# A change to a kernel

A Trainium2 kernel in Tile for eight cores. Each change is traced through the code before it is run; then its result is given, and at the end why.

## The inputs

From the reference program:

~~~python
kernel_name = 'mk_hybrid_d1_jaxref_r8_787530'
~~~

The reference program's inputs, by name, type and shape, before any split over the cores:

~~~text
L0_attn_a_x: bfloat16 [8, 256, 128]
L0_attn_a_w_qkv: bfloat16 [3072, 128]
L0_attn_a_w_out: bfloat16 [128, 1024]
L0_attn_a_rel_bias: bfloat16 [255, 16]
L0_attn_b_w_kv_down: bfloat16 [128, 128]
L0_attn_b_w_kv_up: bfloat16 [128, 2048]
L0_attn_b_w_q: bfloat16 [128, 1024]
L0_attn_b_w_out: bfloat16 [1024, 128]
L0_ffn_Wr: bfloat16 [128, 8]
L0_ffn_br: bfloat16 [8]
L0_ffn_ln_g: bfloat16 [128]
L0_ffn_ln_b: bfloat16 [128]
L0_ffn_W1: bfloat16 [8, 128, 512]
L0_ffn_b1: bfloat16 [8, 512]
L0_ffn_W2: bfloat16 [8, 512, 128]
L0_ffn_b2: bfloat16 [8, 128]
~~~

## The kernel

This version passes the check below.

~~~python
import concourse.bass as bass
from concourse import mybir
from concourse.masks import make_identity
F32 = mybir.dt.float32
BF16 = mybir.dt.bfloat16
U32 = mybir.dt.uint32
ALU = mybir.AluOpType
AF = mybir.ActivationFunctionType
AX = mybir.AxisListType
EPS = 1e-5
SUM_LO, SUM_HI = 1e-15, 1e25
BIAS_LO, BIAS_HI = 1e-13, 1e13
def input_shard_spec():
    return {"L0_attn_a_x": (("core_a", "core_b", "hbm"), None, None)}
def kernel(tc, ins, outs):
    nc = tc.nc
    out = outs[0]
    with tc.sbuf_pool(name="const", bufs=1) as cp, tc.sbuf_pool(name="work", bufs=2) as wp, tc.psum_pool(
        name="big", bufs=4
    ) as pb, tc.psum_pool(name="small", bufs=2) as ps, tc.tile_pool(name="dram", bufs=1, space=bass.MemoryType.DRAM) as dp:
        nc.scalar.preload_act_table_set("natural_log_exp_and_others")
        warm = cp.tile([128, 512], BF16, name="warm")
        nc.vector.memset(warm[:], 0.0)
        xb = cp.tile([128, 2, 128], BF16, name="xb")
        nc.sync.dma_start(out=xb[:], in_=ins["L0_attn_a_x"][0].rearrange("(t p) c -> p t c", p=128))
        rb = ins["L0_attn_a_rel_bias"][:, :]
        rbs = cp.tile([128, 2, 16], BF16, name="rbs")
        nc.scalar.dma_start(out=rbs[:], in_=bass.AP(rb.tensor, rb.offset, [[16, 128], [127 * 16, 2], [1, 16]]))
        wqkv = cp.tile([128, 3, 8, 128], BF16, name="wqkv")
        wsrc = ins["L0_attn_a_w_qkv"][:, :].rearrange("(d s hh h) c -> hh d s h c", s=3, hh=2, h=8)
        for hh in range(2):
            nc.sync.dma_start(out=wqkv[hh * 64 : hh * 64 + 64, 0:2], in_=wsrc[hh][:, 0:2])
        for hh in range(2):
            nc.sync.dma_start(out=wqkv[hh * 64 : hh * 64 + 64, 2:3], in_=wsrc[hh][:, 2:3])
        ident = cp.tile([128, 128], BF16, name="ident")
        make_identity(nc, ident[:])
        va = cp.tile([128, 2, 16, 65], BF16, name="va")
        nc.gpsimd.memset(va[:, :, :, 64:65], 1.0)
        b1 = cp.tile([128, 512], BF16, name="b1")
        nc.gpsimd.memset(b1[:], 0.0)
        b1l = cp.tile([128, 512], BF16, name="b1l")
        nc.gpsimd.memset(b1l[:], 0.0)
        b2 = cp.tile([128, 128], BF16, name="b2")
        nc.gpsimd.memset(b2[:], 0.0)
        bsel = cp.tile([128, 255], BF16, name="bsel")
        nc.gpsimd.memset(bsel[:], 0.0)
        epst = cp.tile([128, 2], F32, name="epst")
        nc.vector.memset(epst[:, 0:1], EPS)
        nc.vector.memset(epst[:, 1:2], EPS * EPS)
        iota = cp.tile([128, 8], F32, name="iota")
        nc.gpsimd.iota(iota[:], pattern=[[1, 8]], base=0, channel_multiplier=0, allow_small_or_imprecise_dtypes=True)
        ohp = [cp.tile([128, 128], BF16, name=f"ohp{t}") for t in range(2)]
        for t in range(2):
            nc.gpsimd.memset(ohp[t][:], 0.0)
        cmask = cp.tile([128, 128], BF16, name="cmask")
        nc.gpsimd.memset(cmask[:], 0.0)
        nc.gpsimd.affine_select(
            out=cmask[:], in_=cmask[:], pattern=[[1, 128]], compare_op=ALU.is_ge, fill=-1e30, base=0, channel_multiplier=-1
        )
        vb = cp.tile([128, 2, 16, 65], BF16, name="vb")
        nc.gpsimd.memset(vb[:, :, :, 64:65], 1.0)
        flip8 = cp.tile([128, 128], BF16, name="flip8")
        nc.gpsimd.memset(flip8[:], 0.0)
        nc.gpsimd.affine_select(
            out=flip8[:], in_=flip8[:], pattern=[[1, 128]], compare_op=ALU.not_equal, fill=8.0, base=-127, channel_multiplier=1
        )
        eb = cp.tile([16, 383], BF16, name="eb")
        nc.vector.memset(eb[:], 1.0)
        ones = cp.tile([128, 128], BF16, name="ones")
        nc.gpsimd.memset(ones[:], 1.0)
        hk = cp.tile([128, 16, 256], BF16, name="hk")
        pad = dp.tile([16, 383], BF16, name="pad")
        woa = cp.tile([128, 1024], BF16, name="woa")
        w1 = cp.tile([128, 8, 512], BF16, name="w1")
        def load_w1(g):
            es = slice(4 * g, 4 * g + 4)
            return nc.sync.dma_start(out=w1[:, es], in_=ins["L0_ffn_W1"][es, :, :].rearrange("e d f -> d e f"))
        def bias_factors():
            p = ps.tile([16, 2, 128], BF16, tag="s1", name="rbp")
            for a in range(2):
                turned = nc.tensor.transpose(p[:, a, :], rbs[:, a, :], ident[:])
            nrow = cp.tile([16, 1], F32, name="nrow")
            nc.vector.tensor_scalar(nrow[:], p[:, 1, 127:128], -1.0, None, ALU.mult)
            nc.scalar.activation(eb[:, 0:128], p[:, 0, :], AF.Exp, bias=nrow[:])
            nc.scalar.activation(eb[:, 128:254], p[:, 1, 1:127], AF.Exp, bias=nrow[:])
            with tc.issue_after(nc.sync.dma_start(out=pad[:, :], in_=eb[:]).ins):
                load_w1(0)
            pa = pad[:, :]
            for h0 in (0, 4):
                for hh in range(2):
                    hs = hh * 8 + h0
                    last = nc.sync.dma_start(
                        out=hk[:, hs : hs + 4, :],
                        in_=bass.AP(pa.tensor, pa.offset + hs * 383, [[1, 128], [383, 4], [1, 256]]),
                    )
            return last, turned
        def load_rest():
            nc.sync.dma_start(out=bsel[:, 127:128], in_=ins["L0_ffn_ln_b"][:].unsqueeze(1))
            nc.sync.dma_start(out=b1l[0:8, :], in_=ins["L0_ffn_b1"][:, :])
            nc.sync.dma_start(out=wr[:], in_=ins["L0_ffn_Wr"][:, :])
            brs = ins["L0_ffn_br"][:]
            nc.sync.dma_start(out=br[:], in_=bass.AP(brs.tensor, brs.offset, [[0, 128], [1, 8]]))
            nc.sync.dma_start(out=gb[:], in_=ins["L0_ffn_ln_g"][:].unsqueeze(1))
            nc.sync.dma_start(out=b2[0:8, :], in_=ins["L0_ffn_b2"][:, :])
            nc.sync.dma_start(out=w2[:], in_=ins["L0_ffn_W2"][:, :, :].rearrange("e (p k) d -> p e k d", k=4))
            nc.sync.dma_start(out=wkd[:], in_=ins["L0_attn_b_w_kv_down"][:, :])
            nc.sync.dma_start(out=wku[:], in_=ins["L0_attn_b_w_kv_up"][:, :])
            nc.sync.dma_start(out=wqb[:], in_=ins["L0_attn_b_w_q"][:, :])
            nc.sync.dma_start(out=wob[:], in_=ins["L0_attn_b_w_out"][:, :].rearrange("(k p) c -> p k c", k=8))
        wr = cp.tile([128, 8], BF16, name="wr")
        br = cp.tile([128, 8], BF16, name="br")
        gb = cp.tile([128, 1], BF16, name="gb")
        w2 = cp.tile([128, 8, 4, 128], BF16, name="w2")
        wkd = cp.tile([128, 128], BF16, name="wkd")
        wku = cp.tile([128, 2048], BF16, name="wku")
        wqb = cp.tile([128, 1024], BF16, name="wqb")
        wob = cp.tile([128, 8, 128], BF16, name="wob")
        wps = ps.tile([128, 512], F32, tag="s0", name="wps")
        for _ in range(5):
            nc.tensor.matmul(wps[:], warm[:, 0:128], warm[:], start=True, stop=True)
        last, turned = bias_factors()
        with tc.issue_after(last.ins):
            load_w1(1)
            nc.sync.dma_start(out=woa[:], in_=ins["L0_attn_a_w_out"][:, :])
            load_rest()
        with tc.issue_after(turned.ins):
            for _ in range(4):
                nc.tensor.matmul(wps[:], warm[:, 0:128], warm[:], start=True, stop=True)
        gbf = cp.tile([128, 1], F32, name="gbf")
        nc.gpsimd.tensor_copy(gbf[:], gb[:])
        brf = cp.tile([128, 8], F32, name="brf")
        nc.gpsimd.tensor_copy(brf[:], br[:])
        def rstd(v, t, n, scale):
            ln = wp.tile([128, 2], F32, tag=f"ln{t}", name="ln")
            nc.scalar.activation(ln[:, 0:1], v, AF.Ln, scale=scale, bias=epst[:, 0:1])
            if n > 1:
                nc.scalar.activation(ln[:, 1:2], v, AF.Ln, scale=scale * (1.0 + EPS), bias=epst[:, 1:2])
            r = wp.tile([128, 2], F32, tag=f"r{t}", name="r")
            nc.scalar.activation(r[:, 0:n], ln[:, 0:n], AF.Exp, scale=-0.5)
            return r
        def squares(x, t, bias):
            sq = wp.tile([128, 128], BF16, tag=f"sq{t}", name="sq")
            ss = wp.tile([128, 1], F32, tag=f"ss{t}", name="ss")
            nc.scalar.activation(sq[:], x, AF.Square, bias=bias, accum_out=ss[:])
            return ss
        def to_T(z, t, dst):
            p = ps.tile([128, 128], BF16, tag=f"s{t}", name="zp")
            nc.tensor.transpose(p[:], z[:], ident[:])
            nc.vector.tensor_copy(dst, p[:])
        def ln_first(x, t, dst):
            st = wp.tile([128, 6], F32, tag=f"st{t}", name="st")
            nc.vector.bn_stats(st[:], x[:, t, :])
            mv = wp.tile([128, 2], F32, tag=f"mv{t}", name="mv")
            nc.vector.bn_aggr(mv[:], st[:])
            r = rstd(mv[:, 1:2], t, 1, 1.0)
            z = wp.tile([128, 128], BF16, tag=f"z{t}", name="z")
            nc.vector.tensor_scalar(z[:], x[:, t, :], mv[:, 0:1], r[:, 0:1], ALU.subtract, ALU.mult)
            to_T(z, t, dst)
        def ln_T(x, t, dst):
            nm = wp.tile([128, 1], F32, tag=f"nm{t}", name="nm")
            nc.vector.tensor_scalar(nm[:], rowsum[x.name][:, t : t + 1], -1.0 / 128, None, ALU.mult)
            ss = squares(x[:, t, :], t, nm[:])
            r = rstd(ss[:], t, 1, 1.0 / 128)
            z = wp.tile([128, 128], BF16, tag=f"z{t}", name="z")
            nc.vector.tensor_scalar(z[:], x[:, t, :], nm[:], r[:, 0:1], ALU.add, ALU.mult)
            to_T(z, t, dst)
        xanT = cp.tile([128, 256], BF16, name="xanT")
        for t in range(2):
            ln_first(xb, t, xanT[:, t * 128 : t * 128 + 128])
        wT = cp.tile([128, 3, 8, 128], BF16, name="wT")
        def weights_T(s):
            for g in range(2):
                p = pb.tile([128, 4, 128], BF16, tag="b", name="wtp")
                for h in range(4):
                    nc.tensor.transpose(p[:, h, :], wqkv[:, s, g * 4 + h, :], ident[:])
                (nc.scalar.copy if g else nc.vector.tensor_copy)(wT[:, s, g * 4 : g * 4 + 4], p[:])
        weights_T(0)
        weights_T(1)
        woT = cp.tile([128, 8, 128], BF16, name="woT")
        def prep_wo():
            for g in range(2):
                p = ps.tile([128, 4, 128], BF16, tag="s1", name="wop")
                for k in range(4):
                    c = (g * 4 + k) * 128
                    nc.tensor.transpose(p[:, k, :], woa[:, c : c + 128], ident[:])
                (nc.scalar.copy if g else nc.vector.tensor_copy)(woT[:, g * 4 : g * 4 + 4], p[:])
        def backward(ap):
            return bass.AP(ap.tensor, ap.offset + 127, [*ap.ap[:-1], [-1, 128]])
        def out_T(On, OT, g, t, split):
            p = ps.tile([128, 4, 128], BF16, tag=f"s{t}", name="otp")
            ks = [2 * g, 2 * g + 1, 2 * g + 4, 2 * g + 5] if split else range(4 * g, 4 * g + 4)
            for i, k in enumerate(ks):
                nc.tensor.transpose(p[:, i, :], On[:, 2 * k : 2 * k + 2, :].rearrange("p a b -> p (a b)"), ident[:])
            if split:
                dst = OT[:].rearrange("p (u k) c -> p u k c", u=2)[:, :, 2 * g : 2 * g + 2]
                src = backward(p[:]) if split == "back" else p[:]
                nc.vector.tensor_copy(dst, src.rearrange("p (u k) c -> p u k c", u=2))
            else:
                nc.vector.tensor_copy(OT[:, g * 4 : g * 4 + 4], p[:])
        def attn_out(OT, woX, xin, xout, t):
            y = ps.tile([128, 128], F32, tag=f"s{t}", name="yp")
            for k in range(8):
                nc.tensor.matmul(y[:], OT[:, k, :], woX[:, k, :], start=(k == 0), stop=(k == 7))
            return nc.vector.scalar_tensor_tensor(
                xout[:, t, :], y[:], 1.0, xin[:, t, :], ALU.mult, ALU.add, accum_out=rowsum[xout.name][:, t : t + 1]
            )
        def norm_group(op, dst, inv):
            n = op.shape[1]
            iv = inv.rearrange("p (a h) -> p a h", h=2)
            nc.vector.reciprocal(iv, op[:, :, :, 64])
            nc.vector.tensor_tensor(dst, op[:, :, :, 0:64], iv.unsqueeze(3).to_broadcast([128, n, 2, 64]), ALU.mult)
        def safe_rows(sp, n, w):
            mx = wp.tile([128, n], F32, tag="smx", name="smx")
            nm = wp.tile([128, n], F32, tag="snm", name="snm")
            pr = wp.tile([128, n, 256], BF16, tag="spr", name="spr")
            for k in range(n):
                nc.vector.tensor_reduce(mx[:, k : k + 1], sp[k][:, 0:w], AX.X, ALU.max)
            nc.vector.tensor_scalar(nm[:], mx[:], -0.125, None, ALU.mult)
            for k in range(n):
                nc.scalar.activation(pr[:, k, 0:w], sp[k][:, 0:w], AF.Exp, bias=nm[:, k : k + 1], scale=0.125)
            tp = ps.tile([128, n, 2, 128], BF16, tag="s0", name="stp")
            for k in range(n):
                for jb in range(w // 128):
                    nc.tensor.transpose(tp[:, k, jb, :], pr[:, k, jb * 128 : jb * 128 + 128], ident[:])
            pt = wp.tile([128, n, 2, 128], BF16, tag="spt", name="spt")
            nc.vector.tensor_copy(pt[:, :, 0 : w // 128], tp[:, :, 0 : w // 128])
            return pt
        def bias_a(pt, hh, h0, t):
            hs = hh * 8 + h0
            eng = nc.gpsimd if hh and (not t or h0 < 2 * 3) else nc.vector
            if t:
                pv = pt[:].rearrange("p a b i -> p a (b i)")
                eng.tensor_tensor(pv, pv, hk[:, hs : hs + 2, :], ALU.mult)
            else:
                eng.tensor_tensor(pt[:, :, 0], pt[:, :, 0], hk[:, hs : hs + 2, 128:256], ALU.mult)
        def rows_bias_a(sp, hh, h, t):
            hr = hraw[0][:]
            if t:
                nc.tensor.matmul(sp[:, 0:256], flip8[:], hr[:, :, hh * 8 + h], start=True, stop=False)
            else:
                nc.tensor.matmul(sp[:, 0:128], flip8[:], hr[:, 128:256, hh * 8 + h], start=True, stop=False)
                bias = bass.AP(hr.tensor, hr.offset + hh * 8 + h + 255 * 16, [hr.ap[0], [0, 128]])
                nc.tensor.matmul(sp[:, 128:256], flip8[:], bias, start=False, stop=False)
        hraw = []
        def load_raw_bias():
            hr = cp.tile([128, 256, 16], BF16, name="hr")
            praw = dp.tile([383, 16], BF16, name="praw")
            nc.sync.dma_start(out=praw[0:255, :], in_=rb)
            nc.sync.dma_start(out=praw[255:383, :], in_=rb[254:255, :].to_broadcast([128, 16]))
            pa = praw[:, :]
            src = bass.AP(pa.tensor, pa.offset, [[16, 128], [1, 256 * 16]])
            nc.sync.dma_start(out=hr[:].rearrange("p m h -> p (m h)"), in_=src)
            hraw.append(hr)
        def mask_b(sp, t):
            w = sp.shape[1]
            nc.tensor.matmul(
                sp[:, :, t, :], ident[:], cmask[:].unsqueeze(1).to_broadcast([128, w, 128]), start=True, stop=False
            )
        def rows_mask_b(sp, hh, h, t):
            nc.tensor.matmul(sp[:, t * 128 : t * 128 + 128], cmask[:], ident[:], start=True, stop=False)
        def attend(q, k, v, nb, add, weigh, rows_add, t, inv, split, safe=False):
            OT = wp.tile([128, 8, 128], BF16, tag=f"OT{t}", name="OT")
            On = wp.tile([128, 16, 64], BF16, tag=f"On{t}", name="On")
            back = split == "back"
            Ov = On[:].rearrange("p (hh h) d -> p h hh d", hh=2) if split else On[:].rearrange("p (h hh) d -> p h hh d", hh=2)
            for h in range(8) if safe else ():
                sp = [pb.tile([128, 256], F32, tag="b", name="ssp") for _ in range(2)]
                for hh in range(2):
                    r = slice(hh * 64, hh * 64 + 64)
                    rows_add(sp[hh], hh, h, t)
                    for jb in range(nb):
                        blk = sp[hh][:, jb * 128 : jb * 128 + 128]
                        nc.tensor.matmul(blk, q(t)[r, h, :], k(jb)[r, h, :], start=False, stop=(jb == nb - 1))
                pt = safe_rows(sp, 2, nb * 128)
                op = ps.tile([128, 1, 2, 65], F32, tag="s1", name="sop")
                for hh in range(2):
                    for jb in range(nb):
                        nc.tensor.matmul(
                            op[:, 0, hh, :], pt[:, hh, jb], v[:, jb, h * 2 + hh, :], start=(jb == 0), stop=(jb == nb - 1)
                        )
                norm_group(op, Ov[:, h : h + 1], inv[:, h * 2 : h * 2 + 2])
                if h % 4 == 3:
                    out_T(On, OT, h // 4, t, split)
            w = 4 // nb
            for g in () if safe else range(8 // w):
                sp = [pb.tile([128, w, nb, 128], F32, tag="b", name="sp") for _ in range(2)]
                if add:
                    for hh in range(2):
                        add(sp[hh], t)
                for a in range(w):
                    for jb in range(nb):
                        for hh in range(2):
                            r = slice(hh * 64, hh * 64 + 64)
                            nc.tensor.matmul(
                                sp[hh][:, a, jb, :],
                                k(jb)[r, g * w + a, :],
                                backward(q(t)[r, g * w + a, :]) if back else q(t)[r, g * w + a, :],
                                start=(a == 0 and jb == 0 and not add),
                                stop=(a == w - 1 and jb == nb - 1),
                            )
                pt = [wp.tile([128, w, nb, 128], BF16, tag=f"PT{t}{hh}", name="PT") for hh in range(2)]
                for hh in range(2):
                    nc.scalar.activation(pt[hh][:], sp[hh][:], AF.Exp, scale=0.125)
                    if weigh:
                        weigh(pt[hh], hh, g * w, t)
                for a0 in range(0, w, 2):
                    op = ps.tile([128, 2, 2, 65], F32, tag=f"s{t}", name="op")
                    for a in range(2):
                        for hh in range(2):
                            for jb in range(nb):
                                nc.tensor.matmul(
                                    op[:, a, hh, :],
                                    pt[hh][:, a0 + a, jb, :],
                                    v[:, jb, (g * w + a0 + a) * 2 + hh, :],
                                    start=(jb == 0),
                                    stop=(jb == nb - 1),
                                )
                    h0 = g * w + a0
                    norm_group(op, Ov[:, h0 : h0 + 2], inv[:, h0 * 2 : h0 * 2 + 4])
                if (g * w + w) % 4 == 0:
                    out_T(On, OT, (g * w + w) // 4 - 1, t, split)
            return OT
        aqT = cp.tile([128, 8, 256], BF16, name="aqT")
        akT = cp.tile([128, 8, 256], BF16, name="akT")
        inv = cp.tile([128, 2, 2, 16], F32, name="inv")
        def attn_a_proj(xnT):
            for hp in range(4):
                for s, dst in ((0, aqT), (1, akT)):
                    p = pb.tile([128, 2, 256], F32, tag="b", name="qkp")
                    for j in range(2):
                        nc.tensor.matmul(p[:, j, :], wT[:, s, hp * 2 + j, :], xnT[:], start=True, stop=True)
                    (nc.vector.tensor_copy if s else nc.scalar.copy)(dst[:, hp * 2 : hp * 2 + 2, :], p[:])
            weights_T(2)
            for g in range(2):
                for t in range(2):
                    p = ps.tile([128, 8, 64], F32, tag=f"s{t}", name="vp")
                    nc.tensor.matmul(
                        p[:].rearrange("p a b -> p (a b)"),
                        xnT[:, t * 128 : t * 128 + 128],
                        wT[:, 2, g * 4 : g * 4 + 4, :].rearrange("p a b -> p (a b)"),
                        start=True,
                        stop=True,
                    )
                    (nc.scalar.copy if t else nc.vector.tensor_copy)(va[:, t, g * 8 : g * 8 + 8, 0:64], p[:])
        def attn_a(xin, xout, t, safe=False, prep=None):
            OT = attend(
                lambda t: aqT[:, :, t * 128 : t * 128 + 128],
                lambda t: akT[:, :, t * 128 : t * 128 + 128],
                va, 2, None, bias_a, rows_bias_a, t, inv[:, 0, t], "rows" if safe else "back", safe,
            )
            if prep:
                prep()
            return attn_out(OT, woT, xin, xout, t)
        bqT = [cp.tile([128, 8, 128], BF16, name=f"bqT{t}") for t in range(2)]
        bkT = [cp.tile([128, 8, 128], BF16, name=f"bkT{t}") for t in range(2)]
        def attn_b_proj(xin, t):
            xnT = wp.tile([128, 128], BF16, tag=f"bxnT{t}", name="xnT")
            ln_T(xin, t, xnT[:])
            p = ps.tile([128, 128], F32, tag=f"s{t}", name="lp")
            nc.tensor.matmul(p[:], wkd[:], xnT[:], start=True, stop=True)
            latT = wp.tile([128, 128], BF16, tag=f"latT{t}", name="latT")
            nc.vector.tensor_copy(latT[:], p[:])
            for dst, w, src, eng in ((bqT, wqb, xnT, nc.scalar.copy), (bkT, wku, latT, nc.vector.tensor_copy)):
                for g in range(2):
                    p = ps.tile([128, 4, 128], F32, tag=f"s{t}", name="qkp")
                    for j in range(4):
                        k = g * 4 + j
                        nc.tensor.matmul(p[:, j, :], w[:, k * 128 : k * 128 + 128], src[:], start=True, stop=True)
                    eng(dst[t][:, g * 4 : g * 4 + 4, :], p[:])
            for g in range(2):
                p = ps.tile([128, 8, 64], F32, tag=f"s{t}", name="vp")
                nc.tensor.matmul(
                    p[:].rearrange("p a b -> p (a b)"),
                    latT[:],
                    wku[:, 1024 + g * 512 : 1024 + g * 512 + 512],
                    start=True,
                    stop=True,
                )
                (nc.scalar.copy if g else nc.vector.tensor_copy)(vb[:, t, g * 8 : g * 8 + 8, 0:64], p[:])
        def attn_b(xin, xout, t, safe=False):
            OT = attend(lambda t: bqT[t], lambda t: bkT[t], vb, t + 1, mask_b, None, rows_mask_b, t, inv[:, 1, t], None, safe)
            return attn_out(OT, wob, xin, xout, t)
        def ffn_route(xin, t):
            z = wp.tile([128, 128], BF16, tag=f"z{t}", name="z")
            total = rowsum[xin.name][:, t : t + 1].to_broadcast([128, 128])
            nc.vector.scalar_tensor_tensor(z[:], total, -1.0 / 128, xin[:, t, :], ALU.mult, ALU.add)
            zT = wp.tile([128, 128], BF16, tag=f"zT{t}", name="zT")
            to_T(z, t, zT[:])
            r = rstd(squares(z[:], t, 0.0)[:], t, 2, 1.0 / 128)
            lp = ps.tile([128, 8], F32, tag=f"s{t}", name="lgp")
            nc.tensor.matmul(lp[:], zT[:], wr[:], start=True, stop=True)
            lg = wp.tile([128, 8], F32, tag=f"lg{t}", name="lg")
            nc.vector.scalar_tensor_tensor(lg[:], lp[:], r[:, 0:1], brf[:], ALU.mult, ALU.add)
            mx = wp.tile([128, 8], F32, tag=f"mx{t}", name="mx")
            nc.vector.max(mx[:], lg[:])
            ix = wp.tile([128, 8], U32, tag=f"ix{t}", name="ix")
            nc.vector.max_index(ix[:], mx[:], lg[:])
            ohr = wp.tile([128, 8], BF16, tag=f"ohr{t}", name="ohr")
            nc.vector.scalar_tensor_tensor(
                ohr[:], iota[:], ix[:, 0:1], r[:, 1:2].to_broadcast([128, 8]), ALU.is_equal, ALU.mult
            )
            xnT = wp.tile([128, 128], BF16, tag=f"fxnT{t}", name="fxnT")
            if xin.name == x3.name:
                nc.vector.tensor_scalar(xnT[:], zT[:], gbf[:, 0:1], None, ALU.mult)
            else:
                nc.scalar.activation(xnT[:], zT[:], AF.Copy, scale=gbf[:, 0:1])
            xm = wp.tile([128, 8, 128], BF16, tag=f"xm{t}", name="xm")
            for g in range(2):
                mp = ps.tile([128, 4, 128], BF16, tag=f"s{t}", name="mp")
                for e in range(4):
                    nc.tensor.transpose(mp[:, e, :], ohr[:, g * 4 + e : g * 4 + e + 1].to_broadcast([128, 128]), ident[:])
                nc.vector.tensor_tensor(
                    xm[:, g * 4 : g * 4 + 4, :], mp[:], xnT[:].unsqueeze(1).to_broadcast([128, 4, 128]), ALU.mult
                )
            oh = ohp[t]
            nc.vector.tensor_scalar(oh[:, 0:8], iota[:], ix[:, 0:1], None, ALU.is_equal)
            ohf = wp.tile([128, 8], F32, tag=f"ohf{t}", name="ohf")
            nc.vector.tensor_scalar(ohf[:], iota[:], ix[:, 0:1], None, ALU.is_equal)
            p = ps.tile([128, 128], BF16, tag=f"s{t}", name="ohp")
            nc.tensor.transpose(p[:], oh[:], ident[:])
            ohT = wp.tile([128, 128], BF16, tag=f"ohT{t}", name="ohT")
            nc.vector.tensor_copy(ohT[:], p[:])
            ld = wp.tile([128, 8], F32, tag=f"ld{t}", name="ld")
            nc.vector.tensor_scalar(ld[:], lg[:], mx[:, 0:1], None, ALU.subtract)
            le = wp.tile([128, 8], F32, tag=f"le{t}", name="le")
            gs = wp.tile([128, 1], F32, tag=f"gs{t}", name="gs")
            nc.scalar.activation(le[:], ld[:], AF.Exp, accum_out=gs[:])
            gate = wp.tile([128, 1], F32, tag=f"gate{t}", name="gate")
            nc.vector.reciprocal(gate[:], gs[:])
            return xm, ohT, oh, ohf, gate
        def ffn_mlp(xin, xout, t, routed, last=False):
            xm, ohT, oh, ohf, gate = routed
            hT = wp.tile([128, 4, 128], BF16, tag=f"hT{t}", name="hT")
            for k0 in (0, 2):
                hp = ps.tile([128, 2, 128], F32, tag=f"s{t}", name="hp")
                for e0 in (0, 4):
                    for k in range(2):
                        for e in range(e0, e0 + 4):
                            nc.tensor.matmul(
                                hp[:, k, :],
                                w1[:, e, :].rearrange("d (p k) -> d p k", k=4)[:, :, k0 + k],
                                xm[:, e, :],
                                start=(e == 0 and k == 0),
                                stop=False,
                            )
                for k in range(2):
                    nc.tensor.matmul(
                        hp[:, k, :],
                        b1[:].rearrange("e (p k) -> e p k", k=4)[:, :, k0 + k],
                        ohT[:],
                        start=False,
                        stop=(k == 1),
                    )
                nc.scalar.activation(hT[:, k0 : k0 + 2], hp[:], AF.Relu)
            zm = wp.tile([128, 8, 128], BF16, tag=f"zm{t}", name="zm")
            for e0, n, act in ((0, 4, False), (4, 2, True), (6, 2, False)) if last and t else ((0, 4, True), (4, 4, False)):
                zp = pb.tile([128, n, 128], F32, tag="b", name="z2p")
                for k in range(4):
                    nc.tensor.matmul(zp[:], hT[:, k, :], w2[:, e0 : e0 + n, k, :], start=(k == 0), stop=(k == 3))
                if act:
                    for e in range(n):
                        nc.scalar.activation(zm[:, e0 + e, :], zp[:, e, :], AF.Copy, scale=ohf[:, e0 + e : e0 + e + 1])
                else:
                    nc.vector.tensor_tensor(
                        zm[:, e0 : e0 + n, :], zp[:], oh[:, e0 : e0 + n].unsqueeze(2).to_broadcast([128, n, 128]), ALU.mult
                    )
            yp = ps.tile([128, 128], F32, tag=f"s{t}", name="yp")
            nc.tensor.matmul(yp[:], ohT[:], b2[:], start=True, stop=False)
            for e in range(8):
                nc.tensor.matmul(yp[:], ident[:], zm[:, e, :], start=False, stop=(e == 7))
            acc = None if last else rowsum[xout.name][:, t : t + 1]
            nc.vector.scalar_tensor_tensor(
                xout[t][:, 0:128] if last else xout[:, t, :], yp[:], gate[:, 0:1], xin[:, t, :], ALU.mult, ALU.add, accum_out=acc
            )
        x1 = cp.tile([128, 2, 128], F32, name="x1")
        x2 = cp.tile([128, 2, 128], F32, name="x2")
        x3 = cp.tile([128, 2, 128], F32, name="x3")
        mine = [cp.tile([128, 136 - 8 * t], BF16, name=f"mine{t}") for t in range(2)]
        nc.gpsimd.memset(mine[0][:, 128:136], 0.0)
        every = [cp.tile([128, 8, 136 - 8 * t], BF16, name=f"every{t}") for t in range(2)]
        def count_bad():
            cl = wp.tile([128, 64], F32, tag="cl", name="cl")
            rows = inv[:].rearrange("p k t h -> p (k t h)")
            nc.vector.tensor_scalar(cl[:], rows, 1.0 / SUM_HI, 1.0 / SUM_LO, ALU.max, ALU.min)
            bad = wp.tile([128, 65], BF16, tag="bad", name="bad")
            nc.gpsimd.memset(bad[:], 0.0)
            nc.vector.tensor_tensor(bad[:, 0:64], cl[:], rows, ALU.not_equal)
            cb = wp.tile([16, 254], BF16, tag="cb", name="cb")
            nc.vector.tensor_scalar(cb[:], eb[:, 129:383], BIAS_LO, BIAS_HI, ALU.max, ALU.min)
            nc.vector.tensor_tensor(cb[:], cb[:], eb[:, 129:383], ALU.not_equal)
            nc.vector.tensor_reduce(bad[0:16, 64:65], cb[:], AX.X, ALU.max)
            bc = pb.tile([128, 65], F32, tag="b", name="bc")
            nc.tensor.matmul(bc[:], ones[:], bad[:], start=True, stop=True)
            nc.vector.tensor_reduce(mine[0][:, 128:129], bc[:], AX.X, ALU.max)
        def gather(t):
            with tc.collective(replica_groups=[list(range(8))], shared_outs=[every[t][:]], sems=1) as cc:
                (recv,) = cc.sems
                cc.remote_dma_broadcast_einops(every[t][:], mine[t][:], remote_sem=recv, repeat="R p c -> S p R c")
                cc.wait_inc(recv, 16, acquire=[every[t][:]])
            nc.sync.dma_start(
                out=out[:, t * 128 : t * 128 + 128, :].rearrange("r p c -> p r c"), in_=every[t][:, :, 0:128]
            )
        def b1_shift():
            bp = pb.tile([128, 512], F32, tag="b", name="bp")
            nc.tensor.matmul(bp[:], ident[:], b1l[:], start=True, stop=False)
            for e in range(8):
                nc.tensor.matmul(bp[:], bsel[:, 127 - e : 255 - e], w1[:, e, :], start=False, stop=(e == 7))
            nc.scalar.copy(b1[0:8, :], bp[0:8, :])
        rowsum = {x.name: cp.tile([128, 2], F32, name=f"rowsum{i}") for i, x in enumerate((x1, x2, x3))}
        attn_a_proj(xanT)
        attn_a(xb, x1, 0, prep=prep_wo)
        r0 = ffn_route(x1, 0)
        late = attn_a(xb, x1, 1, prep=b1_shift)
        r1 = ffn_route(x1, 1)
        ffn_mlp(x1, x2, 0, r0)
        attn_b_proj(x2, 0)
        ffn_mlp(x1, x2, 1, r1)
        attn_b_proj(x2, 1)
        attn_b(x2, x3, 0)
        r0 = ffn_route(x3, 0)
        attn_b(x2, x3, 1)
        r1 = ffn_route(x3, 1)
        with tc.issue_after(late.ins):
            count_bad()
        ffn_mlp(x3, mine, 0, r0, True)
        gather(0)
        ffn_mlp(x3, mine, 1, r1, True)
        flag = cp.tile([128, 1], mybir.dt.int32, name="flag")
        nc.vector.tensor_reduce(flag[:], every[0][:, :, 128], AX.X, ALU.max)
        gather(1)
        redo = nc.values_load(flag[0:1, 0:1], min_val=0, max_val=128 * 65)
        with tc.If(redo > 0, preferred_fallthrough_block=False):
            load_raw_bias()
            for t in range(2):
                attn_a(xb, x1, t, safe=True)
            for t in range(2):
                ffn_mlp(x1, x2, t, ffn_route(x1, t))
            for t in range(2):
                attn_b_proj(x2, t)
            for t in range(2):
                attn_b(x2, x3, t, safe=True)
            for t in range(2):
                ffn_mlp(x3, mine, t, ffn_route(x3, t), True)
            for t in range(2):
                gather(t)
~~~

## The check

Each version is built for the chip and then run in the instruction-level simulator with its race detector on. The run must end, and the outputs must be finite and agree with the reference within bounds. A version can fail by a data race, a semaphore race, a deadlock, NaN or inf, wrong values, a read of memory that it has not written, or a refusal by the build. The simulator fills memory that was never written with NaN and refuses most reads of bytes that still belong to an earlier tile. Tile gives a tile its slot at its first write; tiles of one tag take their slots in the order in which the code first writes them, while other ready work may be reordered; a deadlock over slots is found when the kernel is built.

## Change 1, to the kernel above

~~~diff
--- before.py
+++ after.py
@@ -44,9 +44,6 @@
         nc.gpsimd.memset(b2[:], 0.0)
         bsel = cp.tile([128, 255], BF16, name="bsel")
         nc.gpsimd.memset(bsel[:], 0.0)
-        epst = cp.tile([128, 2], F32, name="epst")
-        nc.vector.memset(epst[:, 0:1], EPS)
-        nc.vector.memset(epst[:, 1:2], EPS * EPS)
         iota = cp.tile([128, 8], F32, name="iota")
         nc.gpsimd.iota(iota[:], pattern=[[1, 8]], base=0, channel_multiplier=0, allow_small_or_imprecise_dtypes=True)
         ohp = [cp.tile([128, 128], BF16, name=f"ohp{t}") for t in range(2)]
@@ -127,21 +124,19 @@
             for _ in range(4):
                 nc.tensor.matmul(wps[:], warm[:, 0:128], warm[:], start=True, stop=True)
         gbf = cp.tile([128, 1], F32, name="gbf")
-        nc.gpsimd.tensor_copy(gbf[:], gb[:])
+        nc.gpsimd.tensor_scalar(gbf[:], gb[:], (1.0 + EPS) ** -0.5, None, ALU.mult)
         brf = cp.tile([128, 8], F32, name="brf")
         nc.gpsimd.tensor_copy(brf[:], br[:])
-        def rstd(v, t, n, scale):
-            ln = wp.tile([128, 2], F32, tag=f"ln{t}", name="ln")
-            nc.scalar.activation(ln[:, 0:1], v, AF.Ln, scale=scale, bias=epst[:, 0:1])
-            if n > 1:
-                nc.scalar.activation(ln[:, 1:2], v, AF.Ln, scale=scale * (1.0 + EPS), bias=epst[:, 1:2])
+        def rstd(v, t, n=1):
             r = wp.tile([128, 2], F32, tag=f"r{t}", name="r")
-            nc.scalar.activation(r[:, 0:n], ln[:, 0:n], AF.Exp, scale=-0.5)
+            for i in range(n):
+                eps = EPS * EPS / (1.0 + EPS) if i else EPS
+                nc.gpsimd.tensor_scalar(r[:, i : i + 1], v, eps, -0.5, ALU.add, ALU.pow)
             return r
         def squares(x, t, bias):
             sq = wp.tile([128, 128], BF16, tag=f"sq{t}", name="sq")
             ss = wp.tile([128, 1], F32, tag=f"ss{t}", name="ss")
-            nc.scalar.activation(sq[:], x, AF.Square, bias=bias, accum_out=ss[:])
+            nc.scalar.activation(sq[:], x, AF.Square, bias=bias, scale=128**-0.5, accum_out=ss[:])
             return ss
         def to_T(z, t, dst):
             p = ps.tile([128, 128], BF16, tag=f"s{t}", name="zp")
@@ -152,17 +147,17 @@
             nc.vector.bn_stats(st[:], x[:, t, :])
             mv = wp.tile([128, 2], F32, tag=f"mv{t}", name="mv")
             nc.vector.bn_aggr(mv[:], st[:])
-            r = rstd(mv[:, 1:2], t, 1, 1.0)
+            r = rstd(mv[:, 1:2], t)
             z = wp.tile([128, 128], BF16, tag=f"z{t}", name="z")
             nc.vector.tensor_scalar(z[:], x[:, t, :], mv[:, 0:1], r[:, 0:1], ALU.subtract, ALU.mult)
             to_T(z, t, dst)
         def ln_T(x, t, dst):
-            nm = wp.tile([128, 1], F32, tag=f"nm{t}", name="nm")
-            nc.vector.tensor_scalar(nm[:], rowsum[x.name][:, t : t + 1], -1.0 / 128, None, ALU.mult)
-            ss = squares(x[:, t, :], t, nm[:])
-            r = rstd(ss[:], t, 1, 1.0 / 128)
+            nm = wp.tile([128, 2], F32, tag=f"nm{t}", name="nm")
+            for i, k in enumerate((-1.0 / 128 * 128**-0.5, -1.0 / 128)):
+                nc.vector.tensor_scalar(nm[:, i : i + 1], rowsum[x.name][:, t : t + 1], k, None, ALU.mult)
+            r = rstd(squares(x[:, t, :], t, nm[:, 0:1])[:], t)
             z = wp.tile([128, 128], BF16, tag=f"z{t}", name="z")
-            nc.vector.tensor_scalar(z[:], x[:, t, :], nm[:], r[:, 0:1], ALU.add, ALU.mult)
+            nc.vector.tensor_scalar(z[:], x[:, t, :], nm[:, 1:2], r[:, 0:1], ALU.add, ALU.mult)
             to_T(z, t, dst)
         xanT = cp.tile([128, 256], BF16, name="xanT")
         for t in range(2):
@@ -386,7 +381,7 @@
             nc.vector.scalar_tensor_tensor(z[:], total, -1.0 / 128, xin[:, t, :], ALU.mult, ALU.add)
             zT = wp.tile([128, 128], BF16, tag=f"zT{t}", name="zT")
             to_T(z, t, zT[:])
-            r = rstd(squares(z[:], t, 0.0)[:], t, 2, 1.0 / 128)
+            r = rstd(squares(z[:], t, 0.0)[:], t, 2)
             lp = ps.tile([128, 8], F32, tag=f"s{t}", name="lgp")
             nc.tensor.matmul(lp[:], zT[:], wr[:], start=True, stop=True)
             lg = wp.tile([128, 8], F32, tag=f"lg{t}", name="lg")
~~~

### Trace

**Step 1. The hunks in order.**
- Hunk 1 removes `epst` ([128, 2] F32, pool `const`) and its two Vector memsets.
- Hunk 2a makes `gbf` from `gb` by a GpSimd `tensor_scalar` with factor (1+EPS)^-0.5 instead of a copy.
- Hunk 2b rewrites `rstd(v, t, n=1)`: tag `ln{t}` goes, and tag `r{t}` is written one column at a time by GpSimd add then pow.
- Hunk 2c adds `scale=128**-0.5` to the Square in `squares`.
- Hunk 3a shortens the `rstd` call in `ln_first`.
- Hunk 3b widens `nm` (tag `nm{t}`) to [128, 2], with two factors, and `ln_T` uses column 0 for the bias and column 1 for centring.
- Hunk 4 shortens the `rstd` call in `ffn_route`, with n = 2.

No PSUM tile, named semaphore or DMA line is altered.

**Step 2. Removal of `epst`.** Does any reader remain? Its readers were `bias=epst[:, 0:1]` and `bias=epst[:, 1:2]`, both inside the old `rstd`, and both are gone. No other line names it. The old call form `rstd(v, t, n, scale)` appeared in `ln_first`, `ln_T` and `ffn_route`; all three are rewritten, so no fourth positional argument is left for the three-parameter function. `AF.Ln` has no user now, while `Exp` remains in the preloaded set, and the other functions were already in use.

**Step 3. Scaling in `squares`.** The Trainium skill's page on ScalarE activation LUTs gives an ACTIVATE as func(scale·in + bias), so the bias is not scaled and must carry the factor itself. Let s = 128^-0.5 = 0.0883883.
- In `ln_T`, i = 0 writes column 0 as rowsum · (-1/128 · s) = -mean·s, and i = 1 writes column 1 as -mean. The Square gives (s·x - s·mean)² = (x-mean)²/128, and `accum_out` sums 128 of these: exactly the variance.
- In `ffn_route`, z is already centred and the bias is 0.0, so the sum is Σz²/128, the variance again.

Is the 1/128 applied twice, or lost? The old `scale=1.0 / 128` was in the removed `Ln` lines, and the new `rstd` has no scale, so it is applied once. In `ln_first`, `mv[:, 1:2]` is the `bn_aggr` variance and formerly went in with scale 1.0, so it also needs none.

**Step 4. Columns of `nm`.** `bias` reads `nm[:, 0:1]` and the centring reads `nm[:, 1:2]` with `ALU.add`, then `r[:, 0:1]` with `ALU.mult`: (x - mean)·r. Both columns have a Vector writer ahead of their readers in the code, and the columns match their factors. Swapped columns would centre by a value 11.3 times too small; the printed order is the right one. Tile orders the ScalarE read after the Vector write.

**Step 5. The first column of `r`.** For i = 0, `eps` is EPS, giving (v + 1e-5)^-0.5. The old value was exp(-0.5·ln(v·scale + EPS)), the same function. With n = 1, `range(1)` writes only column 0, and `ln_first` and `ln_T` read only `r[:, 0:1]`. Column 1 stays unwritten there and no line reads it.

**Step 6. The second column and `gbf`.** For i = 1 the old value was (v(1+EPS) + EPS²)^-0.5. The new one is (v + EPS²/(1+EPS))^-0.5, which equals the old value times (1+EPS)^0.5. The missing factor (1+EPS)^-0.5 must come once elsewhere.
- `r[:, 1:2]` goes only into `ohr`, which is transposed into `mp`.
- `xm` is `mp` times `xnT`.
- `xnT` is `zT` times `gbf`, on Vector for x3 and on ScalarE for x1.

Both branches use `gbf`, so the product has the factor exactly once. Does `gbf` serve anything else, which would now be off? No other use is printed; `b1_shift` uses `bsel`, loaded from `ln_b`. The 5e-6 relative factor would be below bf16 rounding in any case. Both of `ffn_route`'s columns are written, since n = 2 gives i = 0 and i = 1.

**Step 7. Range of the power.** Can the base be negative or zero? `ss` is a sum of squares, at least 0, and `mv` column 1 is a variance. The smallest base in column 1 is about 1e-10, whose result is 1e5, finite in fp32 and in bf16 `ohr`. In column 0 the limit is about 316. No NaN or inf follows.

**Step 8. Legality on GpSimd.** The PSUM page of the Trainium skill bars GpSimd from PSUM. The inputs are `mv[:, 1:2]` and `ss[:]`, both from `wp`, and `gb` from `cp`; the outputs are `r` from `wp` and `gbf` from `cp`. All are SBUF, so that rule is kept. The constants are immediates, and the operands start on 4-byte boundaries; bf16 `gb` starts its own tile. Whether GpSimd accepts `ALU.pow` as the second operation, and how accurately it evaluates it, the Trainium skill does not say; this remains an uncertainty, not a finding.

**Step 9. Order between engines.** The removed chain was Vector or ScalarE to ScalarE `Ln`, then ScalarE `Exp`, then Vector. The new chain is producer, GpSimd, Vector. Every operand is a Tile-tracked tile, with no critical section around it, so Tile generates the waits, including those between successive Pool instructions where bytes depend. In `rstd`, i = 0 and i = 1 read the same `v` and write bytes 0–3 and 4–7 of `r`, so neither needs the other's result. Vector and GpSimd may contend for the shared port, which costs time only.

**Step 10. Can the FIFO of GpSimd deadlock?** The `gbf` instruction precedes `ln_first`'s `rstd` in the code and waits for the `gb` load. If issued first, it holds the early `rstd` back. That load waits behind `last`, hence on `pad`, `eb` and the transposes of `rbs`. Does any of these need `r`? They need `ident`, `nrow` and `rbs`; the GpSimd work behind `ident` is earlier. No cycle, only delay. The later Pool work, such as `bias_a` and the `bad` memset, is not needed by an earlier `rstd`.

**Step 11. Slots and space.** Tag `r{t}` with two buffers is first written in code order for each t: `ln_first`, route on x1, `ln_T`, route on x3, then the redo block. The third use waits for `ln_first`'s z, which is long past. `nm` grows by 4 bytes per element row, while `ln` and `epst` vanish, so space is not strained.

**Step 12. Weighing.** The algebra closes in all three callers, every read column has a writer, and no stale name remains. The riskiest new access is the GpSimd pow writing `r[:, i : i + 1]`; its SBUF operands and Tile-tracked dependencies close placement and ordering, and the positive base closes NaN. The remaining doubt is a build refusal of pow on that engine, which no printed line supports. The forecast is that the version will pass.

Verdict before the run: it passes the check (chance of passing: 85 in 100).

### Result

The version was refused by the build.

~~~text
AssertionError: tensor_scalar on nc.gpsimd: op0=add and op1=pow must each be one of bypass, add, subtract, mult, max, min, is_equal, is_gt, is_ge, is_le, is_lt, the Pool engine's TENSOR_SCALAR op set (neuron-cc: NCC_IXCG966 "Instruction engine check failed (Pool)"; a bit-vector op pair is a Vector-engine-only form there, NCC_IBIR766). not_equal and the bit-vector ops run on nc.vector.tensor_scalar; divide, pow, mod and abs_max on neither engine's tensor_scalar
~~~

## Why change 1 failed

Another version passed the same check. Against the failing version:

~~~diff
--- before.py
+++ after.py
@@ -44,6 +44,11 @@
         nc.gpsimd.memset(b2[:], 0.0)
         bsel = cp.tile([128, 255], BF16, name="bsel")
         nc.gpsimd.memset(bsel[:], 0.0)
+        epst = cp.tile([128, 2], F32, name="epst")
+        nc.vector.memset(epst[:, 0:1], EPS)
+        nc.vector.memset(epst[:, 1:2], EPS * EPS / (1.0 + EPS))
+        half = cp.tile([128, 2], F32, name="half")
+        nc.vector.memset(half[:], -0.5)
         iota = cp.tile([128, 8], F32, name="iota")
         nc.gpsimd.iota(iota[:], pattern=[[1, 8]], base=0, channel_multiplier=0, allow_small_or_imprecise_dtypes=True)
         ohp = [cp.tile([128, 128], BF16, name=f"ohp{t}") for t in range(2)]
@@ -129,9 +134,8 @@
         nc.gpsimd.tensor_copy(brf[:], br[:])
         def rstd(v, t, n=1):
             r = wp.tile([128, 2], F32, tag=f"r{t}", name="r")
-            for i in range(n):
-                eps = EPS * EPS / (1.0 + EPS) if i else EPS
-                nc.gpsimd.tensor_scalar(r[:, i : i + 1], v, eps, -0.5, ALU.add, ALU.pow)
+            nc.gpsimd.tensor_tensor(r[:, 0:n], v.to_broadcast([128, n]), epst[:, 0:n], ALU.add)
+            nc.gpsimd.tensor_tensor(r[:, 0:n], r[:, 0:n], half[:, 0:n], ALU.pow)
             return r
         def squares(x, t, bias):
             sq = wp.tile([128, 128], BF16, tag=f"sq{t}", name="sq")
~~~

The build stops at `nc.gpsimd.tensor_scalar(r[:, i : i + 1], v, eps, -0.5, ALU.add, ALU.pow)` in `rstd`. The message gives the rule: on `nc.gpsimd`, each of op0 and op1 of a `tensor_scalar` must belong to a listed Pool set. `add` is in that set and `pow` is not, so the pair is refused. It adds that `pow` is on neither engine's `tensor_scalar`, so moving the line to `nc.vector` would not have helped. The first call, from `ln_first` with n = 1, is enough to trigger the refusal. The other new Pool `tensor_scalar`, the one that writes `gbf` with `ALU.mult`, uses a listed op and appears unchanged in the passing version.

The repair's second hunk replaces the line by two `nc.gpsimd.tensor_tensor` calls, `ALU.add` with `epst` and `ALU.pow` with `half`. The first hunk supplies those operands: `epst` holds EPS and `EPS * EPS / (1.0 + EPS)`, and `half` holds -0.5 in both columns. The same (v + eps)^-0.5 is computed through another instruction form, so this is a cure within what the check shows. The kernel before the change never asked for `pow`: it used `AF.Ln` and then `AF.Exp` with `scale=-0.5` on ScalarE.

On a chip. The build refuses this version, so no program exists and nothing reaches a chip.

The trace in hindsight. Step 8 raised the right question and left it open. It named "Whether GpSimd accepts `ALU.pow` as the second operation" and called it "an uncertainty, not a finding". A false step is step 12, which passed over it as a refusal "no printed line supports" and forecast a pass. The op pair was named but never settled as a rule of its own; memory, alignment and ordering were worked through.

The printed code gave a warning: the Pool instructions before the change use `mult` and no `pow`, and every inverse square root went through `AF.Ln` and `AF.Exp`. That shows a new op on a new engine, though the op set itself comes from the message.

Step 11's "4 bytes per element row" should read 4 bytes of data per partition in each buffer. The algebra of steps 3 to 6 agrees with the passing version, which keeps the same constants.

To carry over. When a change moves arithmetic to a `tensor_scalar` on `nc.gpsimd`, check op0 and op1 separately against the op set of that engine and that instruction form; `pow` is refused there and on `nc.vector.tensor_scalar`, while the passing version builds with it in `nc.gpsimd.tensor_tensor`.
